# Reordering the per-group pipeline of the conv stage: earlier prefetch of input rows on the sync queue, and reordered layer-0, turn, input-split and edge-column work on the Scalar and Vector engines

A Trainium2 kernel in raw Bass, reviewed for correctness before it was run.

## The reference

~~~python
import numpy as np
import jax
import jax.numpy as jnp
def _softmax(x, axis=-1):
    return jax.nn.softmax(x, axis=axis)
def _gelu(x):
    return jax.nn.gelu(x, approximate=True)
def _silu(x):
    return jax.nn.silu(x)
def _sigmoid(x):
    return jax.nn.sigmoid(x)
def _layernorm(x, axis=-1, eps=1e-05):
    m = jnp.mean(x, axis=axis, keepdims=True)
    v = jnp.var(x, axis=axis, keepdims=True)
    return (x - m) / jnp.sqrt(v + eps)
def _scatter_add(tgt, idx, src, axis=0):
    return tgt.at[idx].add(src)
def _segment_sum(src, seg, n):
    return jax.ops.segment_sum(src, seg, n)
kernel_name = 'mk_adaln_ffn_d1_seqx_r8_534d3f'
def setup_inputs(seed: int=0):
    np.random.seed(seed)
    _w = jnp.asarray
    def _rec_inputs():
        import jax
        import jax.numpy as jnp
        _rk = jax.random.key(seed)
        x = -0.0003929 + 0.9999 * jax.random.normal(jax.random.fold_in(_rk, 1), (128, 32, 512), jnp.float32)
        _lenS = 32 - jax.random.randint(jax.random.fold_in(_rk, 7), (128,), 0, max(1, 32 // 4) + 1, jnp.int32)
        _lenS2 = 32 - jax.random.randint(jax.random.fold_in(_rk, 8), (128,), 0, max(1, 32 // 4) + 1, jnp.int32)
        cond_512 = 0.00782532 + 1.00527 * jax.random.normal(jax.random.fold_in(_rk, 11), (128, 64), jnp.float32)
        return (x, cond_512)
    x, cond_512 = _rec_inputs()
    def _L0_cond_setup():
        import jax, jax.numpy as jnp
        from jax import lax
        import numpy as np
        CIN, COUT, K, STYLE_DIM = (32, 32, 3, 64)
        N_LAYERS = 4
        TYPES = ('same', 'upsample', 'same', 'downsample')
        SCALE = 1.0 / float(np.sqrt(CIN * K ** 2))
        EPS = 1e-08
        _BK = np.array([1.0, 3.0, 3.0, 1.0], dtype=np.float32)
        BLUR_K = _BK / _BK.sum()
        def _blur(x, kern, pad):
            B, C, _ = x.shape
            xp = jnp.pad(x, ((0, 0), (0, 0), (pad[0], pad[1])))
            w = jnp.broadcast_to(kern.astype(x.dtype)[None, None, :], (C, 1, kern.shape[0]))
            return lax.conv_general_dilated(xp, w, (1,), 'VALID', feature_group_count=C, dimension_numbers=('NCH', 'OIH', 'NCH'))
        def _conv_same(x, w):
            p = (K - 1) // 2
            return lax.conv_general_dilated(x[None], w, (1,), [(p, p)], dimension_numbers=('NCH', 'OIH', 'NCH'))[0]
        def _conv_down(x, w):
            return lax.conv_general_dilated(x[None], w, (2,), 'VALID', dimension_numbers=('NCH', 'OIH', 'NCH'))[0]
        def _conv_up(x, w_t):
            return lax.conv_transpose(x[None], w_t, (2,), 'VALID', dimension_numbers=('NCH', 'IOH', 'NCH'), transpose_kernel=True)[0]
        def _layer(x, style, w, b, mw, mb, typ):
            s = style @ mw.T + mb
            weight = SCALE * w * s[:, None, :, None]
            demod = lax.rsqrt(jnp.sum(weight * weight, axis=(2, 3)) + EPS)
            weight = weight * demod[:, :, None, None]
            blur_k = jnp.asarray(BLUR_K)
            if typ == 'same':
                out = jax.vmap(_conv_same)(x, weight) + b[None, :, None]
            elif typ == 'upsample':
                out = jax.vmap(_conv_up)(x, weight.transpose(0, 2, 1, 3)) + b[None, :, None]
                out = _blur(out, 2.0 * blur_k, (1, 1))
            elif typ == 'downsample':
                xb = _blur(x, blur_k, (2, 2))
                out = jax.vmap(_conv_down)(xb, weight) + b[None, :, None]
            else:
                raise NotImplementedError(typ)
            return out
        key = jax.random.key(seed)
        ks = jax.random.split(key, 6)
        B, L = (16, 512)
        return {'x': jax.random.normal(ks[0], (B, CIN, L), dtype=jnp.float32), 'style': jax.random.normal(ks[1], (B, STYLE_DIM), dtype=jnp.float32), 'weights': jax.random.normal(ks[2], (N_LAYERS, COUT, CIN, K), dtype=jnp.float32), 'biases': jax.random.normal(ks[3], (N_LAYERS, COUT), dtype=jnp.float32) * 0.1, 'mod_w': jax.random.normal(ks[4], (N_LAYERS, CIN, STYLE_DIM), dtype=jnp.float32) / np.sqrt(STYLE_DIM), 'mod_b': 1.0 + 0.1 * jax.random.normal(ks[5], (N_LAYERS, CIN), dtype=jnp.float32)}
    _L0_cond_all = _L0_cond_setup()
    _L0_cond_in = {k: v for k, v in _L0_cond_all.items() if k in ('weights', 'biases', 'mod_w', 'mod_b')}
    del _L0_cond_all
    def _L0_ffn_setup():
        import jax, jax.numpy as jnp
        import numpy as np
        H = 512
        I = 256
        E = 16
        TOPK = 4
        SI = 256
        key = jax.random.key(seed)
        ks = jax.random.split(key, 9)
        s = 0.02
        return {'hidden_states': jax.random.normal(ks[0], (2, 256, H), dtype=jnp.float32), 'gate_w': jax.random.normal(ks[1], (E, H), dtype=jnp.float32) * s, 'bias': jnp.zeros((E,), dtype=jnp.float32), 'Wg': jax.random.normal(ks[2], (E, I, H), dtype=jnp.float32) * s, 'Wu': jax.random.normal(ks[3], (E, I, H), dtype=jnp.float32) * s, 'Wd': jax.random.normal(ks[4], (E, H, I), dtype=jnp.float32) * s, 'Sg': jax.random.normal(ks[5], (SI, H), dtype=jnp.float32) * s, 'Su': jax.random.normal(ks[6], (SI, H), dtype=jnp.float32) * s, 'Sd': jax.random.normal(ks[7], (H, SI), dtype=jnp.float32) * s}
    _L0_ffn_all = _L0_ffn_setup()
    _L0_ffn_in = {k: v for k, v in _L0_ffn_all.items() if k in ('gate_w', 'bias', 'Wg', 'Wu', 'Wd', 'Sg', 'Su', 'Sd')}
    del _L0_ffn_all
    return {'x': x, 'cond_512': cond_512, 'L0_cond_weights': _L0_cond_in['weights'], 'L0_cond_biases': _L0_cond_in['biases'], 'L0_cond_mod_w': _L0_cond_in['mod_w'], 'L0_cond_mod_b': _L0_cond_in['mod_b'], 'L0_ffn_gate_w': _L0_ffn_in['gate_w'], 'L0_ffn_bias': _L0_ffn_in['bias'], 'L0_ffn_Wg': _L0_ffn_in['Wg'], 'L0_ffn_Wu': _L0_ffn_in['Wu'], 'L0_ffn_Wd': _L0_ffn_in['Wd'], 'L0_ffn_Sg': _L0_ffn_in['Sg'], 'L0_ffn_Su': _L0_ffn_in['Su'], 'L0_ffn_Sd': _L0_ffn_in['Sd']}
def reference(x, cond_512, L0_cond_weights, L0_cond_biases, L0_cond_mod_w, L0_cond_mod_b, L0_ffn_gate_w, L0_ffn_bias, L0_ffn_Wg, L0_ffn_Wu, L0_ffn_Wd, L0_ffn_Sg, L0_ffn_Su, L0_ffn_Sd):
    import jax
    import jax.numpy as jnp
    def _L0_cond_ref(x, style, weights, biases, mod_w, mod_b):
        import jax, jax.numpy as jnp
        from jax import lax
        import numpy as np
        CIN, COUT, K, STYLE_DIM = (32, 32, 3, 64)
        N_LAYERS = 4
        TYPES = ('same', 'upsample', 'same', 'downsample')
        SCALE = 1.0 / float(np.sqrt(CIN * K ** 2))
        EPS = 1e-08
        _BK = np.array([1.0, 3.0, 3.0, 1.0], dtype=np.float32)
        BLUR_K = _BK / _BK.sum()
        def _blur(x, kern, pad):
            B, C, _ = x.shape
            xp = jnp.pad(x, ((0, 0), (0, 0), (pad[0], pad[1])))
            w = jnp.broadcast_to(kern.astype(x.dtype)[None, None, :], (C, 1, kern.shape[0]))
            return lax.conv_general_dilated(xp, w, (1,), 'VALID', feature_group_count=C, dimension_numbers=('NCH', 'OIH', 'NCH'))
        def _conv_same(x, w):
            p = (K - 1) // 2
            return lax.conv_general_dilated(x[None], w, (1,), [(p, p)], dimension_numbers=('NCH', 'OIH', 'NCH'))[0]
        def _conv_down(x, w):
            return lax.conv_general_dilated(x[None], w, (2,), 'VALID', dimension_numbers=('NCH', 'OIH', 'NCH'))[0]
        def _conv_up(x, w_t):
            return lax.conv_transpose(x[None], w_t, (2,), 'VALID', dimension_numbers=('NCH', 'IOH', 'NCH'), transpose_kernel=True)[0]
        def _layer(x, style, w, b, mw, mb, typ):
            s = style @ mw.T + mb
            weight = SCALE * w * s[:, None, :, None]
            demod = lax.rsqrt(jnp.sum(weight * weight, axis=(2, 3)) + EPS)
            weight = weight * demod[:, :, None, None]
            blur_k = jnp.asarray(BLUR_K)
            if typ == 'same':
                out = jax.vmap(_conv_same)(x, weight) + b[None, :, None]
            elif typ == 'upsample':
                out = jax.vmap(_conv_up)(x, weight.transpose(0, 2, 1, 3)) + b[None, :, None]
                out = _blur(out, 2.0 * blur_k, (1, 1))
            elif typ == 'downsample':
                xb = _blur(x, blur_k, (2, 2))
                out = jax.vmap(_conv_down)(xb, weight) + b[None, :, None]
            else:
                raise NotImplementedError(typ)
            return out
        out = x
        for i, typ in enumerate(TYPES):
            out = _layer(out, style, weights[i], biases[i], mod_w[i], mod_b[i], typ)
        return out
    def _L0_ffn_ref(hidden_states, gate_w, bias, Wg, Wu, Wd, Sg, Su, Sd):
        import jax, jax.numpy as jnp
        import numpy as np
        H = 512
        I = 256
        E = 16
        TOPK = 4
        SI = 256
        orig_shape = hidden_states.shape
        x = hidden_states.reshape(-1, orig_shape[-1])
        scores = jax.nn.sigmoid(x @ gate_w.T) + bias
        topk_w, topk_idx = jax.lax.top_k(scores, TOPK)
        topk_w = topk_w / (jnp.sum(topk_w, axis=-1, keepdims=True) + 1e-20)
        cw = jnp.sum(jax.nn.one_hot(topk_idx, E, dtype=x.dtype) * topk_w[..., None], axis=1)
        g = jnp.einsum('th,eih->eti', x, Wg)
        u = jnp.einsum('th,eih->eti', x, Wu)
        z = jax.nn.silu(g) * u
        zw = z * cw.T[:, :, None]
        out = jnp.einsum('eti,ehi->th', zw, Wd)
        out = out + jax.nn.silu(x @ Sg.T) * (x @ Su.T) @ Sd.T
        return out.reshape(orig_shape)
    x = x + _L0_ffn_ref(_L0_cond_ref(x, cond_512, L0_cond_weights, L0_cond_biases, L0_cond_mod_w, L0_cond_mod_b), L0_ffn_gate_w, L0_ffn_bias, L0_ffn_Wg, L0_ffn_Wu, L0_ffn_Wd, L0_ffn_Sg, L0_ffn_Su, L0_ffn_Sd)
    return x
_drawn_inputs = setup_inputs
def setup_inputs(seed=0):
    import zlib
    import numpy as np
    out = dict(_drawn_inputs(seed))
    spreads = {'L0_ffn_bias': (0.0, 0.8)}
    factors = {'L0_cond_biases': 5.876,
     'L0_cond_mod_b': 8.0,
     'L0_ffn_gate_w': 7.847,
     'L0_ffn_Wg': 5.924,
     'L0_ffn_Wu': 5.851,
     'L0_ffn_Wd': 5.824,
     'L0_ffn_Sg': 2.967,
     'L0_ffn_Su': 2.9,
     'L0_ffn_Sd': 2.936}
    for name, (base, spread) in spreads.items():
        noise = np.random.default_rng([zlib.crc32(name.encode()), seed]).standard_normal(out[name].shape)
        drawn = base * np.exp(spread * noise) if base else spread * noise
        out[name] = jnp.asarray(drawn.astype(out[name].dtype))
    for name, factor in factors.items():
        out[name] = (out[name] * factor).astype(out[name].dtype)
    return out
~~~

## The kernel before

This version passed the check below.

Parts that the change does not touch are left out, as marked.

~~~python
from contextlib import ExitStack
import concourse.bass as bass
from concourse import mybir
P = 128
F32 = mybir.dt.float32
F32R = mybir.dt.float32r
BF16 = mybir.dt.bfloat16
I32 = mybir.dt.int32
U32 = mybir.dt.uint32
ALU = mybir.AluOpType
ACT = mybir.ActivationFunctionType
AX_X = mybir.AxisListType.X
def mk_adaln_ffn(nc, x, style, cw, cb, mod_w, mod_b, gate_w, ebias, Wg, Wu, Wd, Sg, Su, Sd, out):
    B, C, L = x.shape
    NL, _, _, K = cw.shape
    SD = style.shape[1]
    E, I, H = Wg.shape
    TOPK = 4
    T = B * C
    G = T // P
    NB = P // C
    HC = H // P
    IC = I // P
    JOB = 2 * P
    MAXJOBS = T // JOB
    assert 2 * MAXJOBS == T // P
    COLS = T // P
    PAD = 2 * P
    TAPS = (3, 6, 3, 6)
    TAP0 = (0, 3, 9, 12)
    NT = sum(TAPS)
    UP, SAME, DOWN, SQ = K, K + 1, K + 3, K + 7
    NM = K + 7
    Q = P // C
    W = 2 * L // Q
    SCALE = 1.0 / float(C * K * K) ** 0.5
    assert L == 512 and H == L and C * NB == P and 2 * I == 512 and NL == 4 and K == 3
    JOBS = TOPK * T // JOB + E
    WBANK = (2, 3, 6, 7, 0, 2)
    EARLY_WBANK = ((2, 3, 6, 7, 4, 5), (1, 2, 3, 6, 0, 4))
    BK = (1 / 8, 3 / 8, 3 / 8, 1 / 8)
    UPK = tuple(2 * b for b in BK)
    x_rows = x.rearrange("b c l -> (b c) l")
    h_rows = nc.dram_tensor("h_rows", [T + PAD, H], F32, kind="Internal").ap()
    lists = nc.dram_tensor("lists", [P * E * COLS, 2], F32, kind="Internal").ap()
    with ExitStack() as ctx:
        def sb(name, shape, dt=F32):
            return ctx.enter_context(nc.sbuf_tensor(name, shape, dt))
        def sem(name):
            return ctx.enter_context(nc.semaphore(name))
        bank = [ctx.enter_context(nc.psum_tensor(f"bank{i}", [P, 512], F32)) for i in range(8)]
# ... lines 52 to 90 left out
        wdn = [[sb(f"wdn{b}_{x}", [P, IC, H], F32R) for x in ("hi", "lo")] for b in range(2)]
        xraw = sb("xraw", [P, 2, L])
        xbase = sb("xbase", [P, 2, L])
        x0 = [sb("x0_hi", [P, L + 2], F32R), sb("x0_lo", [P, L + 2], F32R)]
        x1p = sb("x1p", [P, 2, 2, L // 2], F32R)
        x1 = sb("x1", [P, 2, NB, W], F32R)
# ... lines 97 to 151 left out
        names = ("style_loaded taps_loaded bias_loaded gate_loaded iota_done consts_done dve_step taps_ready mats_ready modt_ready modt_copied "
                 "s_psum diag_t wts_hi wts_lo dem_psum sqrt_done s_ready scales_ready gate_t "
                 "raw_loaded w_t w_hi w_lo fill_written "
                 "x_loaded0 x_loaded1 base_loaded0 base_loaded1 x0_hi x0_lo "
                 "l0_done l1_done l2_done l3_done t1_ready t2_ready t3_ready h_ready "
                 "x1_ready x1_stacked x2_ready x3_ready xt_t xt_hi xt_lo up_done sg_ready z_ready "
                 "logits_done sig_ready mask_ready prefix_done place_ready zt_t zt_hi zt_lo down_done "
# ... lines 159 to 162 left out
        S = {n: sem(n) for n in names}
        LANDS = {nc.gpsimd.engine: "pool", nc.scalar.engine: "act", nc.vector.engine: "dve", nc.tensor.engine: "pe"}
        def land(eng):
            eng.sem_inc(S[f"landed_{LANDS[eng.engine]}"], 1)
        def products(pe, hi, lo, hi_wait=None, lo_wait=None):
            for passes, wait in ((hi, hi_wait), (lo, lo_wait)):
                if wait is not None:
                    pe.wait_ge(*wait)
                for dst, a, b, start, stop in passes:
                    r = pe.matmul(dst, a, b, start=start, stop=stop)
            return r
        def in_passes(dst, fixed, data, fixed_first, first, last):
            order = (lambda f, x: (f, x)) if fixed_first else (lambda f, x: (x, f))
            hi = [(dst,) + order(f[a], x[0]) for f, x in zip(fixed, data) for a in range(2)]
            lo = [(dst,) + order(f[0], x[1]) for f, x in zip(fixed, data)]
            hi = [p + (first and n == 0, False) for n, p in enumerate(hi)]
            lo = [p + (False, last and n == len(lo) - 1) for n, p in enumerate(lo)]
            return hi, lo
        def in_lists(value, least, most):
            return nc.s_assert_within(value, least, most, skip_runtime_bounds_check_because=
                                      "an expert has at most MAXJOBS jobs, so its columns are its own in the lists")
        def routed(eng, expert):
# ... lines 185 to 187 left out
            with eng.Fori(0, turns) as p:
                for u in range(2):
                    i = p * 2 + u
                    def one():
                        first = eng.value_load(table[0:1, bass.ds(i, 1), 2], min_val=0, max_val=JOBS)
                        end = eng.value_load(table[0:1, bass.ds(i, 1), 3], min_val=1, max_val=JOBS)
                        expert(i, first, end, 1 - u)
                    if u == 0:
# ... lines 196 to 199 left out
        MATRICES = ((0, 0, K), (1, SAME, 2), (2, DOWN, 4), (None, UP, 1))
        def wbank(n, c):
            return bank[(EARLY_WBANK[n] if isinstance(n, int) else WBANK)[c]]
        def matrices(eng, blocks, copy):
            for q in blocks:
# ... lines 205 to 219 left out
        @block.sync
        def _(sp):
            sp.dma_start(modw[:], mod_w.rearrange("l c d -> (l c) d")).then_inc(S["style_loaded"], 16)
            sp.dma_start(sty[:], style).then_inc(S["style_loaded"], 16)
            for q in range(Q):
                sp.dma_start(wnat[C * q:C * q + C].rearrange("o l i k -> o l (i k)"),
                             cw.rearrange("l o i k -> o l (i k)")).then_inc(S["taps_loaded"], 16)
            sp.dma_start(xraw[:, 0, :], x_rows[0:P, :]).then_inc(S["x_loaded0"], 16)
            sp.dma_start(gnat[:], gate_w).then_inc(S["gate_loaded"], 16)
            sp.dma_start(wraw[:, 0:IC, :], Sg.rearrange("(m p) h -> p m h", p=P)).then_inc(S["raw_loaded"], 16)
            sp.dma_start(wraw[:, IC:, :], Su.rearrange("(m p) h -> p m h", p=P)).then_inc(S["raw_loaded"], 16)
            sp.dma_start(wdraw[:], Sd.rearrange("(m p) i -> p m i", p=P)).then_inc(S["raw_loaded"], 16)
            sp.dma_start(xraw[:, 1, :], x_rows[P:2 * P, :]).then_inc(S["x_loaded1"], 16)
            for g in range(2):
                sp.dma_start(xbase[:, g, :], x_rows[P * g:P * g + P, :]).then_inc(S[f"base_loaded{g}"], 16)
            sp.wait_ge(S["consts_done"], 1)
            for n in range(PAD // P):
                sp.dma_start(h_rows[T + P * n:T + P * n + P, :], zrow[:]).then_inc(S["fill_written"], 16)
            sp.dma_start(lists.rearrange("(p n) w -> p n w", p=P), all_lists[:]).then_inc(S["fill_written"], 16)
            def stack(g):
                sp.wait_ge(S["x1_ready"], g * 2 + 2)
                if not (isinstance(g, int) and g == 0):
                    sp.wait_ge(S["l1_done"], g * 2)
                for q, (plane, src, dst) in enumerate(((1, 0, 1), (0, 0, 0), (1, 0, 0), (0, 1, 0))):
                    n = W - src - dst
                    for b in range(NB):
                        sp.dma_start(x1[C * q:C * q + C, :, b, dst:dst + n].bitcast(F32),
                                     x1p[C * b:C * b + C, :, plane, src:src + n].bitcast(F32)).then_inc(S["x1_stacked"], 16)
            stack(0)
            def body(g, par, k, head=False, tail=0):
                if tail < 2:
                    if tail < 1:
                        sp.wait_ge(S["x0_hi"], g + 1)
                        sp.wait_ge(S["x0_lo"], g + 1)
                        sp.dma_start(xraw[:, par, :], x_rows[bass.ds(P * (g + 2), P), :]).then_inc(S[f"x_loaded{par}"], 16)
                    if tail < 1 or g < G - 1:
                        stack(g + 1)
                if not head:
                    sp.wait_ge(S["o_ready"], g)
                    sp.dma_start(out[bass.ds(P * (g - 1), P), :], orow[:, 1 - par, :]).then_inc(S[f"o_written{1 - par}"], 16)
                    if tail < 1:
                        sp.dma_start(xbase[:, 1 - par, :], x_rows[bass.ds(P * (g + 1), P), :]).then_inc(S[f"base_loaded{1 - par}"], 16)
                if tail < 2:
                    sp.wait_ge(S["h_ready"], g + 1)
                    for q in range(Q):
                        sp.dma_start(h_rows[bass.ds(P * g, P), q * (L // Q):(q + 1) * (L // Q)].rearrange("(b c) w -> c b w", b=NB),
                                     hrow[C * q:C * q + C, par]).then_inc(S[f"h_written{par}"], 16)
            def load_expert(number):
                sp.dma_start(wraw[:, 0:IC, :], Wg[bass.ds(number, 1)].rearrange("a (m p) h -> p (a m) h", p=P)).then_inc(S["raw_loaded"], 16)
                sp.dma_start(wraw[:, IC:, :], Wu[bass.ds(number, 1)].rearrange("a (m p) h -> p (a m) h", p=P)).then_inc(S["raw_loaded"], 16)
                sp.dma_start(wdraw[:], Wd[bass.ds(number, 1)].rearrange("a (m p) i -> p (a m) i", p=P)).then_inc(S["raw_loaded"], 16)
            body(0, 0, 0, head=True)
            body(1, 1, None)
            body(2, 0, None)
            sp.wait_ge(S["w_t"], HC + IC)
            load_expert(0)
            with sp.Fori(1, (G - 4) // 2) as it:
                for u in range(2):
                    body(it * 2 + (1 + u), (1 + u) % 2, None)
            body(G - 3, 1, None)
            body(G - 2, 0, None, tail=1)
            sp.dma_start(xbase[:, 1, :], x_rows[P * (G - 1):P * G, :]).then_inc(S["base_loaded1"], 16)
            body(G - 1, 1, None, tail=1)
            body(G, 0, None, tail=2)
            sp.wait_ge(S["scattered0"], 16 * TOPK * (G // 2))
            sp.wait_ge(S["scattered1"], 16 * TOPK * (G // 2))
            sp.dma_start(all_lists[:], lists.rearrange("(p n) w -> p n w", p=P)).then_inc(S["lists_loaded"], 16)
            sp.wait_ge(S["table_ready"], 1)
            experts = sp.value_load(meta[0:1, 1:2], min_val=1, max_val=E)
            with sp.Fori(0, experts) as i:
                sp.wait_ge(S["w_t"], (i + 2) * (HC + IC))
                load_expert(sp.value_load(table[0:1, bass.ds(i + 1, 1), 0], min_val=0, max_val=E - 1))
            sp.wait_ge(S["raw_loaded"], (experts + 2) * 48)
            sp.sem_inc(S["landed_sp"], 1)
        @block.gpsimd
        def _(pool):
# ... lines 296 to 309 left out
            for n in range(PAD // P):
                pool.dma_start(out[T + P * n:T + P * n + P, :], zrow[:]).then_inc(S[f"b_added{n}"], 16)
            def scatter(g, par):
                pool.wait_ge(S["place_ready"], g + 1)
                land(pool)
                for k in range(TOPK):
                    pool.indirect_dma_start(
                        out=lists, out_offset=bass.IndirectOffsetOnAxis(ap=place[:, par, k:k + 1], axis=0),
                        in_=entry[:, par, k, :], in_offset=None).then_inc(S[f"scattered{par}"], 16)
            with pool.Fori(0, G // 2) as it:
                for u in range(2):
# ... lines 321 to 325 left out
            def column(i):
                return pool.value_load(table[0:1, bass.ds(i, 1), 1], min_val=0, max_val=(E - 1) * COLS)
            def gather(u):
                pool.indirect_dma_start(out=xg[:, u, :], out_offset=None, in_=h_rows,
                                        in_offset=bass.IndirectOffsetOnAxis(ap=gid[:, u, :], axis=0)).then_inc(S[f"b_gathered{u}"], 16)
            start = column(0)
            for u in range(2):
                pool.tensor_copy(gid[:, u, :], all_ids[:, bass.ds(start + u, 1)]).then_inc(S["gather_id"], 1)
            pool.wait_ge(S["gather_id"], 2)
            for u in range(2):
# ... lines 336 to 338 left out
            def add(u):
                pool.indirect_dma_start(out=out, out_offset=bass.IndirectOffsetOnAxis(ap=sid[:, u, :], axis=0),
                                        in_=yb[:, u, :], in_offset=None, compute_op=ALU.add).then_inc(S[f"b_added{u}"], 16)
            def add_last(j):
# ... lines 343 to 353 left out
            def job(j, here, ahead):
                for u in range(2):
                    pool.wait_ge(S[f"b_gathered{u}"], 16 * (j + 1))
                    land(pool)
                    pool.tensor_copy(gid[:, u, :], all_ids[:, bass.ds(ahead + u, 1)]).then_inc(S["gather_id"], 1)
                for u in range(2):
                    pool.wait_ge(S["gather_id"], j * 2 + (3 + u))
# ... lines 361 to 364 left out
                for u in range(2):
                    pool.tensor_copy(sid_next[:, u, :], all_ids[:, bass.ds(here + u, 1)]).then_inc(S["scatter_id"], 1)
            for u in range(2):
                pool.tensor_copy(sid_next[:, u, :], pad_i[:, u:u + 1]).then_inc(S["scatter_id"], 1)
            experts = pool.value_load(meta[0:1, 1:2], min_val=1, max_val=E)
            with pool.Fori(0, experts) as i:
                here, ahead = column(i), column(i + 1)
                first = pool.value_load(table[0:1, bass.ds(i, 1), 2], min_val=0, max_val=JOBS)
                last = pool.value_load(table[0:1, bass.ds(i, 1), 4], min_val=0, max_val=JOBS - 1)
                with pool.If(first < last):
                    with pool.Fori(first, last) as j:
# ... lines 376 to 385 left out
        def _(act):
# ... lines 387 to 390 left out
            for q in range(Q):
                act.dma_start(modb[C * q:C * q + C, :], mod_b.rearrange("l c -> c l"), allow_slow_non_contiguous=True).then_inc(S["bias_loaded"], 16)
                act.dma_start(cbias[C * q:C * q + C, :], cb.rearrange("l c -> c l"), allow_slow_non_contiguous=True).then_inc(S["bias_loaded"], 16)
            act.dma_start(biasrow[:], ebias.rearrange("(a e) -> a e", a=1).broadcast_to([P, E])).then_inc(S["bias_loaded"], 16)
            act.wait_ge(S["taps_ready"], 1)
            matrices(act, range(Q // 2, Q), lambda dst, src: act.activation(dst, src, ACT.Copy)).then_inc(S["mats_ready"], 1)
            for n, (src, at, m) in enumerate(MATRICES):
                act.wait_ge(S["diag_t"], n + 1) if src is not None else act.wait_ge(S["mats_ready"], 2)
                act.activation(cwt[0][:, at:at + m, :].rearrange("p t m -> p (t m)"), of_matrices(src, at, m),
                               ACT.Copy).then_inc(S["wts_hi"], 1)
            def first_in(g, par, k):
                act.wait_ge(S[f"x_loaded{par}"], 16 * (k + 1))
                land(act)
                act.activation(x0[0][:, 1:L + 1], xraw[:, par, :], ACT.Copy, scale=own[:, 0, bass.ds(g, 1)]).then_inc(S["x0_hi"], 1)
            def evac(g, samples, src, dst, l, done):
                for n, b in enumerate(samples):
                    r = act.activation(dst[:, n], src[:, n], ACT.Identity, scale=cA[:, l, bass.ds(g * NB + b, 1)],
                                       bias=cB[:, l, bass.ds(g * NB + b, 1)])
                r.then_inc(done, 1)
            def layer0(g):
                act.wait_ge(S["l0_done"], g + 1)
                if not (isinstance(g, int) and g == 0):
                    act.wait_ge(S["x1_ready"], g * 2)
                land(act)
                act.activation(t1[:], bank[0][:].rearrange("p (w two) -> p two w", two=2), ACT.Identity,
                               scale=own[:, 1, bass.ds(g, 1)], bias=own[:, 2, bass.ds(g, 1)]).then_inc(S["t1_ready"], 1)
            def body(g, par, k, tail=0):
                early = isinstance(g, int)
                stage = not (early and g == 0)
                if tail < 1:
                    layer0(g + 1)
                if stage:
                    act.wait_ge(S["xt_t"], g)
                    act.activation(xt[0][:, 0].rearrange("p q (b c) -> p q b c", b=NB),
                                   bank[5][:].rearrange("p (b q c) -> p q b c", b=NB, q=Q), ACT.Copy).then_inc(S["xt_hi"], 1)
                if tail < 2:
                    for ph in range(2):
                        act.wait_ge(S["l1_done"], g * 2 + (ph + 1))
                        if stage:
                            act.wait_ge(S["x2_ready"], g * 4 - 2 + 2 * ph)
                        land(act)
                        evac(g, (2 * ph, 2 * ph + 1), bank[1 + ph][:].rearrange("p (b w) -> p b w", b=2),
                             t2[:, 2 * ph:2 * ph + 2, :], 1, S["t2_ready"])
                if stage:
                    act.wait_ge(S["up_done"], g)
                    if not (early and g == 1):
                        act.wait_ge(S["z_ready"], g - 1)
                    act.activation(sg[:, 0, :], bank[6][:, 0:I], ACT.Sigmoid).then_inc(S["sg_ready"], 1)
                if tail < 1 and not (early and g == G - 2):
                    act.wait_ge(S["l0_done"], g + 2)
                    first_in(g + 2, par, k[0] + 1)
                for ph in range(2):
                    if ph == 1 and stage:
                        act.wait_ge(S["zt_t"], g)
                        act.activation(zt[0][:, 0].rearrange("p c t -> p (c t)"), bank[7][:, 0:I], ACT.Copy).then_inc(S["zt_hi"], 1)
                    if tail < 2:
                        act.wait_ge(S["l2_done"], g * 2 + (ph + 1))
                        if stage:
                            act.wait_ge(S["x3_ready"], g * 4 - 2 + 2 * ph)
                        land(act)
                        evac(g, (2 * ph, 2 * ph + 1), bank[3 + ph][:].rearrange("p (b w) -> p b w", b=2),
                             t3[:, 2 * ph:2 * ph + 2, 1:W + 1], 2, S["t3_ready"])
                if stage:
                    act.wait_ge(S["logit_ready"], g)
                    if not (early and g == 1):
                        act.wait_ge(S["mask_ready"], g - 1)
                    act.activation(sig[:], logit[:], ACT.Sigmoid).then_inc(S["sig_ready"], 1)
                if tail < 2:
                    act.wait_ge(S["l3_done"], g + 1)
                    if not (early and g < 2):
                        act.wait_ge(S[f"h_written{par}"], k[0] * (16 * Q))
                        act.wait_ge(S["xt_t"], g - 1)
                    land(act)
                    evac(g, range(NB), bank[1][:].rearrange("p (b w) -> p b w", b=NB), hrow[:, par], 3, S["h_ready"])
            act.wait_ge(S["s_ready"], 1)
            first_in(0, 0, 0)
            act.wait_ge(S["dem_psum"], 1)
            act.activation(dv[:].rearrange("p l g -> p (l g)"), bank[4][:, 0:NL * B], ACT.Sqrt,
                           scale=SCALE * SCALE, bias=epsb[:]).then_inc(S["sqrt_done"], 1)
            act.wait_ge(S["gate_t"], 1)
            act.activation(gwt[:, :, 0, :], bank[6][:, 0:HC * E].rearrange("p (c e) -> p c e", c=HC), ACT.Copy).then_inc(S["wts_hi"], 1)
            act.wait_ge(S["scales_ready"], 1)
            layer0(0)
            first_in(1, 1, 0)
            for c in range(HC + IC):
                weights_hi(0, 0, c)
# ... lines 477 to 490 left out
            def job(j, ahead, b):
                def w(*chunks):
                    for c in chunks if ahead is not None else ():
                        weights_hi(ahead, 1 - b, c)
                def gate(u):
# ... lines 496 to 518 left out
        def _(dve):
# ... lines 520 to 588 left out
            for n, (src, at, m) in enumerate(MATRICES):
                dve.wait_ge(S["wts_hi"], n + 1)
                dve.tensor_tensor(cwt[1][:, at:at + m, :].rearrange("p t m -> p (t m)"), of_matrices(src, at, m),
                                  cwt[0][:, at:at + m, :].rearrange("p t m -> p (t m)").bitcast(F32), ALU.subtract).then_inc(S["wts_lo"], 1)
            def first_in(g, par, k):
                dve.wait_ge(S["x0_hi"], g + 1)
                dve.scalar_tensor_tensor(out=x0[1][:, 1:L + 1], in0=xraw[:, par, :], scalar=own[:, 0, bass.ds(g, 1)],
                                         in1=x0[0][:, 1:L + 1].bitcast(F32), op0=ALU.mult, op1=ALU.subtract).then_inc(S["x0_lo"], 1)
            first_in(0, 0, None)
            dve.wait_ge(S["sqrt_done"], 1)
            link(dve.reciprocal(d[:].rearrange("p l g -> p (l g)"), dv[:].rearrange("p l g -> p (l g)")))
# ... lines 600 to 618 left out
                dve.tensor_tensor(dst, wbank(n, c)[:], hi.bitcast(F32), ALU.subtract).then_inc(S["w_lo"], 1)
            base = [count[0], 0, None]
            def step(ins):
                base[1] += 1
                ins.then_inc(S["dve_step"], 1)
                dve.wait_ge(S["dve_step"], base[0] + base[1] if base[2] is None else base[2] + base[1])
            def split(hi, lo, src, ready):
                ins = dve.tensor_copy(hi, src)
                ins.then_inc(ready, 1)
                return lambda n: (dve.wait_ge(ready, n), dve.tensor_tensor(lo, src, hi.bitcast(F32), ALU.subtract).then_inc(ready, 1))
            def layer0(g):
                dve.wait_ge(S["t1_ready"], g + 1)
                if not (isinstance(g, int) and g == 0):
                    dve.wait_ge(S["x1_stacked"], g * (16 * Q * NB))
                split(x1p[:, 0], x1p[:, 1], t1[:], S["x1_ready"])(g * 2 + 1)
            def body(g, par, k, tail=0):
                early = isinstance(g, int)
                stage = tail < 3 and not (early and g == 0)
                if not (early and g < 2):
                    dve.wait_ge(S["prefix_done"], g - 1)
                    dve.tensor_tensor(cum[:, 1 - par, :], cum[:, par, :], mask[:], ALU.add)
                    step(dve.tensor_tensor(pos[:], bank[7][:, 0:E], region[:], ALU.add))
                    step(dve.tensor_tensor(hotpos[:], hot[:], pos[:].rearrange("p (a e) -> p a e", a=1).broadcast_to([P, TOPK, E]), ALU.mult))
                    step(dve.reduce_sum(key[:], hotpos[:], AX_X))
                    step(dve.tensor_copy(key_i[:], key[:]))
                    dve.tensor_scalar(lane_i[:], key_i[:], P - 1, 9, ALU.bitwise_and, ALU.logical_shift_left)
                    step(dve.tensor_scalar(col_i[:], key_i[:], 7, None, ALU.logical_shift_right))
                    land(dve)
                    dve.tensor_tensor(place[:, par, :], lane_i[:], col_i[:], ALU.add).then_inc(S["place_ready"], 1)
                if tail < 1:
                    layer0(g + 1)
                if stage:
                    dve.wait_ge(S["xt_hi"], g)
                    turned = lambda a: a[:, 0].rearrange("p q (b c) -> p q b c", b=NB)
                    dve.tensor_tensor(turned(xt[1]), bank[5][:].rearrange("p (b q c) -> p q b c", b=NB, q=Q),
                                      turned(xt[0]).bitcast(F32), ALU.subtract).then_inc(S["xt_lo"], 1)
                if tail < 2:
                    for ph in range(2):
                        dve.wait_ge(S["t2_ready"], g * 2 + (ph + 1))
                        two = slice(2 * ph, 2 * ph + 2)
                        for q, w in ((0, 0), (Q - 1, W - 1)):
                            at = t2[C * q:C * q + C, two, w]
                            r = dve.tensor_tensor(at, at, edge[C * q:C * q + C, bass.ds(g * NB + 2 * ph, 2)], ALU.add)
                        step(r)
                        split(x2[0][:, two, 0:W], x2[1][:, two, 0:W], t2[:, two, :], S["x2_ready"])(g * 4 + (2 * ph + 1))
                if stage:
                    dve.wait_ge(S["sg_ready"], g)
                    step(dve.tensor_tensor(z[:, 0, :], sg[:, 0, :], bank[6][:, 0:I], ALU.mult))
                    dve.tensor_tensor(z[:, 0, :], z[:, 0, :], bank[6][:, I:2 * I], ALU.mult).then_inc(S["z_ready"], 1)
                for ph in range(2):
                    if ph == 1 and stage:
                        dve.wait_ge(S["zt_hi"], g)
                        dve.tensor_tensor(zt[1][:, 0].rearrange("p c t -> p (c t)"), bank[7][:, 0:I],
                                          zt[0][:, 0].rearrange("p c t -> p (c t)").bitcast(F32), ALU.subtract).then_inc(S["zt_lo"], 1)
                    if tail < 2:
                        dve.wait_ge(S["t3_ready"], g * 2 + (ph + 1))
                        two = slice(2 * ph, 2 * ph + 2)
                        last = slice(P - C, P)
                        samples = bass.ds(g * NB + 2 * ph, 2)
                        step(dve.tensor_tensor(t3[last, two, 0], bank[1 + ph][last, 0:2], cA[last, 2, samples], ALU.mult))
                        dve.tensor_tensor(t3[last, two, 0], t3[last, two, 0], cB[last, 2, samples], ALU.add)
                        step(dve.memset(t3[last, two, W], 0.0))
                        split(x3[0][:, two, 0:W + 1], x3[1][:, two, 0:W + 1], t3[:, two, :], S["x3_ready"])(g * 4 + (2 * ph + 1))
                if stage:
                    dve.wait_ge(S["logits_done"], g)
                    step(dve.tensor_copy(lpart[:], bank[0][:, E:2 * E]))
                    dve.tensor_tensor(logit[:], bank[0][:, 0:E], lpart[:], ALU.add).then_inc(S["logit_ready"], 1)
                    dve.wait_ge(S["sig_ready"], g)
                    step(dve.tensor_tensor(sc[:], sig[:], biasrow[:], ALU.add))
                    land(dve)
                    step(dve.max(top[:], sc[:]))
                    dve.reduce_sum(tsum[:], top[:, 0:TOPK], AX_X)
                    step(dve.max_index(topi[:], top[:], sc[:]))
                    dve.tensor_scalar(tsum2[:], tsum[:], 1e-20, None, ALU.add)
                    step(dve.tensor_copy(topf[:], topi[:, 0:TOPK]))
                    dve.reciprocal(trec[:], tsum2[:])
                    step(dve.tensor_tensor(hot[:], iota_e[:].rearrange("p (a e) -> p a e", a=1).broadcast_to([P, TOPK, E]),
                                           topf[:].rearrange("p (k a) -> p k a", a=1).broadcast_to([P, TOPK, E]), ALU.is_equal))
                    with nc.allow_low_precision(reason="zeros and ones"):
                        dve.reduce_sum(mask[:], hot[:].rearrange("p k e -> p e k"), AX_X).then_inc(S["mask_ready"], 1)
                    if not (early and g < 3):
                        dve.wait_ge(S[f"scattered{1 - par}"], k * (16 * TOPK))
                    dve.tensor_scalar(entry[:, 1 - par, :, 1], top[:, 0:TOPK], trec[:], None, ALU.mult)
                    step(dve.tensor_copy(entry[:, 1 - par, :, 0], tok[:].broadcast_to([P, TOPK])))
                    dve.tensor_scalar(tok[:], tok[:], float(P), None, ALU.add)
                if tail < 1 and not (early and g == G - 2):
                    first_in(g + 2, par, None)
                if stage:
                    dve.wait_ge(S["down_done"], g)
                    dve.wait_ge(S[f"base_loaded{1 - par}"], (k + 1) * 16)
                    if not (early and g < 3):
                        dve.wait_ge(S[f"o_written{1 - par}"], k * 16)
                    dve.tensor_tensor(orow[:, 1 - par, :], xbase[:, 1 - par, :], bank[5][:], ALU.add).then_inc(S["o_ready"], 1)
            assert P * E * COLS == P << 9 and COLS * P == T and P == 1 << 7
            layer0(0)
            first_in(1, 1, None)
            for c in range(HC + IC):
                weights_lo(0, 0, c)
# ... lines 717 to 771 left out
            def job(j, ahead, b, at):
                def w(*chunks):
                    for c in chunks if ahead is not None else ():
                        weights_lo(ahead, 1 - b, c)
                def glu(u):
# ... lines 777 to 784 left out
                def weighted(u):
                    dve.wait_ge(S["b_down"], j * 2 + (u + 1))
                    dve.wait_ge(S[f"b_added{u}"], 16 * (j + 2))
                    dve.tensor_scalar(yb[:, u, :], bank[6 + u][:], all_lists[:, bass.ds(at + u, 1), 1], None,
                                      ALU.mult).then_inc(S["b_y"], 1)
                w(0, 1)
# ... lines 791 to 801 left out
            def expert(i, first, end, b):
                at = dve.value_load(table[0:1, bass.ds(i, 1), 1], min_val=0, max_val=(E - 1) * COLS)
                job(first, i + 2, b, at)
                with dve.If(first + 1 < end):
# ... lines 806 to 810 left out
        def _(pe):
# ... lines 812 to 819 left out
            pe.wait_ge(S["mats_ready"], 2)
            for dst, at, n in [m for m in MATRICES if m[0] is not None] + [(5, SQ, 4)]:
                for t in range(n):
                    r = pe.transpose(bank[dst][:, P * t:P * t + P], big[:, at + t].rearrange("p q c -> p (q c)"), ident[:])
# ... lines 824 to 846 left out
            def turn_z(u, dst):
                for c in range(IC):
                    r = pe.transpose(dst[:, P * c:P * c + P], z[:, u, P * c:P * c + P], ident[:])
                return r
            def layer0(g):
                if isinstance(g, int) and g == 0:
                    pe.wait_ge(S["wts_lo"], len(MATRICES))
                else:
                    pe.wait_ge(S["t1_ready"], g)
                products(pe, *taps(bank[0][:], [(k, x0, k) for k in range(K)]),
                         (S["x0_hi"], g + 1), (S["x0_lo"], g + 1)).then_inc(S["l0_done"], 1)
            def taps(dst, terms):
                return in_passes(dst, [[cwt[a][:, t, :] for a in range(2)] for t, _, _ in terms],
                                 [[planes[a][:, at:at + L] for a in range(2)] for _, planes, at in terms], True, True, True)
            def columns(dst, terms):
                return in_passes(dst, [[cwt[a][0:n, m, :] for a in range(2)] for m, n, _ in terms],
                                 [[data(a) for a in range(2)] for _, _, data in terms], True, True, True)
            def body(g, par, tail=0):
                early = isinstance(g, int)
                stage = tail < 3 and not (early and g == 0)
                if not (early and g < 2):
                    pe.wait_ge(S["mask_ready"], g - 1)
                    pe.wait_ge(S["zt_lo"], g - 1)
                    pe.matmul(bank[7][:, 0:E], tri[:], mask[:], start=True, stop=False)
                    pe.matmul(bank[7][:, 0:E], ones[:], cum[:, par, :], start=False, stop=True).then_inc(S["prefix_done"], 1)
                if tail < 1:
                    if not (early and g < 2):
                        pe.wait_ge(S["logit_ready"], g - 1)
                    layer0(g + 1)
                if stage:
                    pe.wait_ge(S["h_ready"], g)
                    if not (early and g == 1):
                        pe.wait_ge(S["o_ready"], g - 1)
                    for c in range(HC):
                        r = pe.transpose(bank[5][:, P * c:P * c + P], hrow[:, 1 - par, c, :], ident[:])
                    r.then_inc(S["xt_t"], 1)
                if tail < 2:
                    if early and g == 0:
                        pe.wait_ge(S["w_lo"], HC + IC)
                    if stage:
# ... lines 887 to 893 left out
                if stage:
                    if not (early and g == 1):
                        pe.wait_ge(S["z_ready"], g - 1)
                    products(pe, *up(0, 0, bank[6][:]), (S["xt_hi"], g), (S["xt_lo"], g)).then_inc(S["up_done"], 1)
                if tail < 2:
                    if stage:
                        pe.wait_ge(S["t3_ready"], g * 2)
                    for ph in range(2):
                        both = slice(2 * ph, 2 * ph + 2)
# ... lines 903 to 907 left out
                        products(pe, edge_hi + hi, edge_lo + lo, (S["x2_ready"], g * 4 + (2 * ph + 1)),
                                 (S["x2_ready"], g * 4 + (2 * ph + 2))).then_inc(S["l2_done"], 1)
                if stage:
                    pe.wait_ge(S["z_ready"], g)
                    if not (early and g == 1):
                        pe.wait_ge(S["place_ready"], g - 1)
                    turn_z(0, bank[7]).then_inc(S["zt_t"], 1)
                if stage:
                    if tail < 1:
                        pe.wait_ge(S["t1_ready"], g + 2)
                    elif not (early and g == 1):
                        pe.wait_ge(S["logit_ready"], g - 1)
                    for c in range(HC):
# ... lines 921 to 927 left out
                if tail < 2:
# ... lines 929 to 932 left out
                    products(pe, hi, lo, (S["x3_ready"], g * 4 + 3), (S["x3_ready"], g * 4 + 4)).then_inc(S["l3_done"], 1)
            layer0(0)
            pe.wait_ge(S["wts_lo"], len(MATRICES) + 1)
            pe.wait_ge(S["sqrt_done"], 1)
# ... lines 937 to 953 left out
            def turn_in(j, u):
                pe.wait_ge(S[f"b_gathered{u}"], 16 * (j + 1))
                if isinstance(j, int):
                    pe.wait_ge(S["o_ready"], G)
                else:
# ... lines 959 to 965 left out
            def job(j, ahead, b):
                def w(*chunks):
                    for c in chunks if ahead is not None else ():
                        turn_weights(ahead, c)
                def w_taken(n):
                    if ahead is not None:
                        pe.wait_ge(S["w_lo"], ahead * (HC + IC) + n)
                pe.wait_ge(S["b_zt_lo"], j * 2 + 2)
# ... lines 974 to 1001 left out
_INS = ["x", "cond_512", "L0_cond_weights", "L0_cond_biases", "L0_cond_mod_w", "L0_cond_mod_b", "L0_ffn_gate_w",
        "L0_ffn_bias", "L0_ffn_Wg", "L0_ffn_Wu", "L0_ffn_Wd", "L0_ffn_Sg", "L0_ffn_Su", "L0_ffn_Sd"]
def kernel(**inputs):
# ... lines 1005 to 1010 left out
    for name in _INS:
        a = _np.ascontiguousarray(inputs[name])
        arrays[f"in_{name}"] = a
        args.append(nc.dram_tensor(f"in_{name}", a.shape, _mybir.dt.from_np(a.dtype), kind="ExternalInput").ap())
    B, C, L = inputs["x"].shape
    out = nc.dram_tensor("out_rows", [B * C + 256, L], _mybir.dt.float32, kind="ExternalOutput").ap()
# ... lines 1017 to 1020 left out
~~~

## The change

The change shortens waits in the software pipeline over the 32 token groups without altering any arithmetic. The sync queue fetches the rows of group g+3 in body g instead of g+2, after the stacking copies that the Tensor engine needs sooner. The Scalar and Vector engines finish the transposed activations before the next group's layer 0, and the Scalar engine makes the next high half of the input before the gate sigmoid. The Vector engine computes the edge column of `t3` as soon as the layer-2 products end, while the Scalar engine is still evacuating the rest.

~~~diff
--- before.py
+++ after.py
@@ -245,16 +245,19 @@
                     for b in range(NB):
                         sp.dma_start(x1[C * q:C * q + C, :, b, dst:dst + n].bitcast(F32),
                                      x1p[C * b:C * b + C, :, plane, src:src + n].bitcast(F32)).then_inc(S["x1_stacked"], 16)
             stack(0)
+            sp.wait_ge(S["x0_hi"], 1)
+            sp.wait_ge(S["x0_lo"], 1)
+            sp.dma_start(xraw[:, 0, :], x_rows[P * 2:P * 3, :]).then_inc(S["x_loaded0"], 16)
             def body(g, par, k, head=False, tail=0):
                 if tail < 2:
-                    if tail < 1:
-                        sp.wait_ge(S["x0_hi"], g + 1)
-                        sp.wait_ge(S["x0_lo"], g + 1)
-                        sp.dma_start(xraw[:, par, :], x_rows[bass.ds(P * (g + 2), P), :]).then_inc(S[f"x_loaded{par}"], 16)
                     if tail < 1 or g < G - 1:
                         stack(g + 1)
+                    if tail < 1 and not (isinstance(g, int) and g == G - 3):
+                        sp.wait_ge(S["x0_hi"], g + 2)
+                        sp.wait_ge(S["x0_lo"], g + 2)
+                        sp.dma_start(xraw[:, 1 - par, :], x_rows[bass.ds(P * (g + 3), P), :]).then_inc(S[f"x_loaded{1 - par}"], 16)
                 if not head:
                     sp.wait_ge(S["o_ready"], g)
                     sp.dma_start(out[bass.ds(P * (g - 1), P), :], orow[:, 1 - par, :]).then_inc(S[f"o_written{1 - par}"], 16)
                     if tail < 1:
@@ -416,30 +419,30 @@
                                scale=own[:, 1, bass.ds(g, 1)], bias=own[:, 2, bass.ds(g, 1)]).then_inc(S["t1_ready"], 1)
             def body(g, par, k, tail=0):
                 early = isinstance(g, int)
                 stage = not (early and g == 0)
-                if tail < 1:
-                    layer0(g + 1)
                 if stage:
                     act.wait_ge(S["xt_t"], g)
                     act.activation(xt[0][:, 0].rearrange("p q (b c) -> p q b c", b=NB),
                                    bank[5][:].rearrange("p (b q c) -> p q b c", b=NB, q=Q), ACT.Copy).then_inc(S["xt_hi"], 1)
+                if tail < 1:
+                    layer0(g + 1)
                 if tail < 2:
                     for ph in range(2):
                         act.wait_ge(S["l1_done"], g * 2 + (ph + 1))
                         if stage:
                             act.wait_ge(S["x2_ready"], g * 4 - 2 + 2 * ph)
                         land(act)
                         evac(g, (2 * ph, 2 * ph + 1), bank[1 + ph][:].rearrange("p (b w) -> p b w", b=2),
                              t2[:, 2 * ph:2 * ph + 2, :], 1, S["t2_ready"])
+                if tail < 1 and not (early and g == G - 2):
+                    act.wait_ge(S["l0_done"], g + 2)
+                    first_in(g + 2, par, k[0] + 1)
                 if stage:
                     act.wait_ge(S["up_done"], g)
                     if not (early and g == 1):
                         act.wait_ge(S["z_ready"], g - 1)
                     act.activation(sg[:, 0, :], bank[6][:, 0:I], ACT.Sigmoid).then_inc(S["sg_ready"], 1)
-                if tail < 1 and not (early and g == G - 2):
-                    act.wait_ge(S["l0_done"], g + 2)
-                    first_in(g + 2, par, k[0] + 1)
                 for ph in range(2):
                     if ph == 1 and stage:
                         act.wait_ge(S["zt_t"], g)
                         act.activation(zt[0][:, 0].rearrange("p c t -> p (c t)"), bank[7][:, 0:I], ACT.Copy).then_inc(S["zt_hi"], 1)
@@ -644,15 +647,15 @@
                     dve.tensor_scalar(lane_i[:], key_i[:], P - 1, 9, ALU.bitwise_and, ALU.logical_shift_left)
                     step(dve.tensor_scalar(col_i[:], key_i[:], 7, None, ALU.logical_shift_right))
                     land(dve)
                     dve.tensor_tensor(place[:, par, :], lane_i[:], col_i[:], ALU.add).then_inc(S["place_ready"], 1)
-                if tail < 1:
-                    layer0(g + 1)
                 if stage:
                     dve.wait_ge(S["xt_hi"], g)
                     turned = lambda a: a[:, 0].rearrange("p q (b c) -> p q b c", b=NB)
                     dve.tensor_tensor(turned(xt[1]), bank[5][:].rearrange("p (b q c) -> p q b c", b=NB, q=Q),
                                       turned(xt[0]).bitcast(F32), ALU.subtract).then_inc(S["xt_lo"], 1)
+                if tail < 1:
+                    layer0(g + 1)
                 if tail < 2:
                     for ph in range(2):
                         dve.wait_ge(S["t2_ready"], g * 2 + (ph + 1))
                         two = slice(2 * ph, 2 * ph + 2)
@@ -670,14 +673,15 @@
                         dve.wait_ge(S["zt_hi"], g)
                         dve.tensor_tensor(zt[1][:, 0].rearrange("p c t -> p (c t)"), bank[7][:, 0:I],
                                           zt[0][:, 0].rearrange("p c t -> p (c t)").bitcast(F32), ALU.subtract).then_inc(S["zt_lo"], 1)
                     if tail < 2:
-                        dve.wait_ge(S["t3_ready"], g * 2 + (ph + 1))
                         two = slice(2 * ph, 2 * ph + 2)
                         last = slice(P - C, P)
                         samples = bass.ds(g * NB + 2 * ph, 2)
+                        dve.wait_ge(S["l2_done"], g * 2 + (ph + 1))
                         step(dve.tensor_tensor(t3[last, two, 0], bank[1 + ph][last, 0:2], cA[last, 2, samples], ALU.mult))
                         dve.tensor_tensor(t3[last, two, 0], t3[last, two, 0], cB[last, 2, samples], ALU.add)
+                        dve.wait_ge(S["t3_ready"], g * 2 + (ph + 1))
                         step(dve.memset(t3[last, two, W], 0.0))
                         split(x3[0][:, two, 0:W + 1], x3[1][:, two, 0:W + 1], t3[:, two, :], S["x3_ready"])(g * 4 + (2 * ph + 1))
                 if stage:
                     dve.wait_ge(S["logits_done"], g)
~~~

## The check

The check is the build for the chip, then a run in the instruction-level simulator with its race detector on. The run must end, and the outputs must be finite and agree with the reference within bounds. The ways it can end:

A. it passes
B. a data race: two accesses to the same memory (SBUF, PSUM or DRAM) that nothing orders, a PSUM bank conflict among them
C. a semaphore race: a wait that different increments can meet, or an increment or clear that is not ordered with a wait and can change what the wait sees
D. deadlock or hang: instructions wait on each other for ever, whether the build finds the cycle, the simulator stops, or the run times out
E. NaN or inf turns up in an output or on the way
F. wrong values: finite, but they differ from the reference by more than the check allows
G. a read of memory that was never written or still holds another tile's data, or an access out of bounds
H. the build refuses the kernel: no space, an operand or instruction that the hardware rules do not allow, or a check of the builder such as low-precision accumulation
I. the chip stops the program with an error

## The review, before the run

Constants: T=4096, G=32, Q=4, NB=4, W=256. "Body g" is one engine's pass over group g.

**Prefetch coverage.** The prologue loads group 2. Bodies 0, 1, 2, the loop (it 1..13, so g 3..28) load g+3, which is 3..31. `g == G - 3` is skipped. Each group is loaded once, and the last slice ends at 31·128+128=4096, in bounds. Group g+3 has the parity of `1 - par`, matching both `xraw[:, 1 - par, :]` and its semaphore.

**xraw reuse.** The load overwrites group g+1. Its readers are `first_in(g+1)` on ACT and DVE, and SP waits `x0_hi` and `x0_lo` at g+2, exactly their completions.

**x_loaded counts.** ACT waits 16·(k[0]+2) for group g+2; for group 2 that is 32. The next load on the same semaphore is issued only after ACT has passed the earlier wait and incremented `x0_hi`. Two loads therefore never share one count in flight, the hazard the Trainium skill's DMA page describes.

**Cycles.**
- SP body g waits `x1_ready` 2g+4 and `l1_done` 2g+2, both produced in body g. It then waits `x0_*` g+2, produced in body g-1.
- ACT body g now needs `xt_t` g before `layer0(g+1)`. PE reaches that transpose with only body g-1 results, among them `h_ready` g, `o_ready` g-1, `t1_ready` g+1, `x0_lo` g+2. It never needs `t1_ready` g+2 there; that wait comes later, before the logits.
- DVE waits `xt_hi` g and then `t1_ready` g+2, in ACT's new order.
- ACT `first_in(g+2)` needs SP body g-1 up to its load, which depends on body g-1 results. For g=0 the load is in the prologue.

No cycle found.

**x0 reuse.** ACT keeps `act.wait_ge(S["l0_done"], g + 2)` before the moved `first_in`. PE had waited `x0_lo` g+2 for those products, so both the matmul reads and DVE's read of `x0[0]` are over. DVE's write of `x0[1]` inherits this through `x0_hi`.

**t1, x1p, xt.** `layer0` keeps its own waits on `x1_ready` and `x1_stacked`. Overwriting `xt` is ordered by `xt_t`, which follows the previous group's up and logit matmuls in PE order.

**PSUM.** Bank 0: PE waits `t1_ready` g+2 before the logits and `logit_ready` g-1 before the next layer 0. Bank 5: `o_ready` precedes the transposes, and `xt_hi` orders ACT's read before DVE's. The skill's PSUM page makes even two reads of one bank and quadrant by different engines a collision. DVE now reads `bank[1 + ph]` while ACT reads `bank[3 + ph]`: different banks.

**Least trusted place: the edge column of t3.** `l2_done` at g·2+ph+1 is the same threshold ACT passes before `t3_ready`, so the edge product in `bank[1 + ph]` is complete. PE overwrites bank 1 only after `x3_ready` 4g+3, later than this read.

The old `t3_ready` wait also covered DVE's previous read of `t3`. That now comes through PE: layer 3 of g-1 waits `x3_ready` 4(g-1)+4, and layer 2 of g follows it in program order.

ACT writes `1:W + 1` while DVE writes column 0, with no order between them. The bytes are disjoint. The passing version already has such neighbours: Pool rewrites `gid[:, 0, :]` while the gather through `gid[:, 1, :]` may be in flight, and the stack DMAs interleave strided rows. Column W does overlap ACT's write, and its memset stays behind `t3_ready`. The split follows that wait as well.

**Steps.** The number of `step` calls and `then_inc`s per ACT and DVE body is unchanged, so `base` and their counts hold.

**Tail.** For tail ≥ 1 the moved ACT and DVE blocks are absent; only the t3 order changes.

**Numerics and build.** No compute operand, dtype or shape changes. A few more register expressions appear in loop bodies, a slight build risk.

Chances: A 87%, B 5%, C 2%, D 2%, E 0.5%, F 1%, G 0.5%, H 1.5%, I 0.5%.

Forecast: A

## The result

The version passed the check.

## Which parts matter

Each of these was run through the same check:

- the change without its part at lines 249 to 257 (from `def body(g, par, k, head=False, tail=0):`) of the kernel before: passed the check
- the change without its part at lines 434 to 434 (from `if stage:`) of the kernel before: deadlocked ("DeadlockException: Deadlock detected! / simulate(): machine quiescent with 34 timeline(s) still parked — deadlock: /   core 0 I-117: parked on SemWait { wait: SyncWait { sync_type: semaphore, id: 139, ant_name: Some("x1_ready"), wait_mode: sem_ge_imm, wait_value: Some(6), wait_reg: None }, receive_overhead_ns: 0 }")
- the change without its part at lines 674 to 680 (from `dve.wait_ge(S["t3_ready"], g * 2 + (ph + 1))`) of the kernel before: passed the check

## Why

**What the runs decide.** The full change passes. It also passes without the sync-queue part (lines 249 to 257) and without the `t3` part (lines 674 to 680). Each can be left out on its own with a correct result, so no other part depends on it to pass this check.

**The run that deadlocked.** Counting from the hunk header at 416, line 434 is the `if stage:` before the gate sigmoid. The part there only inserts the `first_in(g + 2, par, k[0] + 1)` block. The deletion of the old block, at 439 to 441, is apparently still in force, so that run has no `first_in` in any ACT body.

- ACT's prologue calls `first_in(0, 0, 0)` and `first_in(1, 1, 0)`, so `x0_hi` stops at 2.
- PE body 1 runs `layer0(2)`, which waits for `x0_hi` 3, before the transposes that raise `xt_t`.
- ACT body 1 waits for `xt_t` 1 before its own `layer0(2)`, so `t1_ready` never reaches 3.
- DVE body 0 makes `layer0(1)`, taking `x1_ready` to 4. Its later `first_in(2)` waits for `x0_hi` 3 and stays there, so `layer0(2)` of body 1 is never reached.
- SP body 0 can finish. SP body 1 then runs `stack(2)`, whose `sp.wait_ge(S["x1_ready"], g * 2 + 2)` asks for 6, the value in the message.

SP thus waits for DVE, DVE for ACT's missing half, and ACT for PE, which lacks the same half. The run shows that the block must exist. It does not show that its old place would fail.

**Moved `first_in` on ACT.** It overwrites `x0[0]` earlier, but keeps `act.wait_ge(S["l0_done"], g + 2)`. PE raised that after waiting for `x0_lo` g+2, so PE's matmuls and DVE's read of the old contents are over. ACT's `layer0(g + 1)`, earlier in the same body, has already waited for the same `l0_done` g+2, so the wait kept beside `first_in` repeats an order that the body's sequence already gives.

**Prefetch of group g+3.** It lands where group g+1 was. SP waits for `x0_hi` and `x0_lo` at g+2, which count the completed reads by ACT and DVE. The threshold g+1 would not by itself cover the new slot, though `stack(g + 1)`, now ahead of the load, already waits for `x1_ready` 2g+4, which comes after layer 0 of group g+1 and so after the same reads. Without `g == G - 3`, body 29 would ask for rows 4096 to 4223 of 4096 (not run).

**Edge column of `t3`.** The new wait on `l2_done` at g·2+ph+1 puts DVE's read of `bank[1 + ph]` after PE's edge product. Layer 3 reuses bank 1 behind `x3_ready` 4g+3, which DVE reaches after both edge reads. Bank 2 comes back with the next layer 1, later in PE order.

ACT fills columns `1:W + 1` while DVE writes column 0, so the bytes are disjoint. Column W is shared, and its memset stays behind `t3_ready`. Moving that wait below the memset would leave two unordered writes to column W (not run). DVE's previous read of `t3` is covered because layer 3 of g-1 waits for `x3_ready` 4g before PE can start layer 2 of g.

**Layer 0 after the turn.** PE issues the `xt_t` transposes on results of body g-1 and earlier, so ACT's wait on `xt_t` g before `layer0(g+1)` closes no cycle. DVE follows the same order through `xt_hi`.

**Not settled.** No run isolates the two layer-0 moves or restores `first_in` to its old place. Nothing shown tells whether the version is faster. Some PE lines for layers 1 to 3 are left out above.

## On a chip

ACT and DVE may now write neighbouring columns of `t3` on the same partitions at the same time; the code makes the bytes disjoint, but nothing shown measures that on a chip. The early edge read may overlap an ACT read of PSUM, and keeping the two from colliding rests on the code placing them in `bank[1 + ph]` and `bank[3 + ph]`.

## The review in hindsight

The forecast of A was right. The deciding step was the treatment of the `t3` edge column: the review did not stop at `l2_done` covering the new PSUM read. It asked what else the old `t3_ready` wait had protected, and found the previous read of `t3` covered through `x3_ready` and PE order. It also separated column 0 from column W, the one ACT also writes.

The cycle check was equally useful, because it placed PE's transposes before any need for `t1_ready` g+2.

There is one small gap. It says "PE overwrites bank 1 only after `x3_ready` 4g+3", but the edge read is from `bank[1 + ph]`, so bank 2 needed its own line. Layer 3's wait on `x3_ready` 4g+3, together with PE's program order, supplies it.

## What to carry to other kernels

When a wait is replaced by an earlier one, list everything the old wait ordered, including the engine's own previous reads and any column another engine also writes, and find a line that still orders each. When a producer block is moved in a hand-synchronised pipeline, check that it is still issued once per group: the run that lost the inserted `first_in` hung, and its message named `x1_ready`, a semaphore further down the chain. Read a left-out-part result for what it actually removes before drawing a conclusion about order.
